# Conditioned adapter MLP feeding a gated leaky recurrence over time

A Trainium2 kernel in raw Bass, and a series of changes to it. Each change is traced through the code, then its result is given.

The sequence is cut into `NBLK` blocks of `TB` steps, and `each_block` runs two peeled blocks, a hardware loop over pairs of blocks, and the peeled last blocks on the sync, tensor, scalar and vector engines. While the engines run the recurrence of block `n`, `side_work` and `late_side_work` prepare blocks `n + 1` and `n + 2` and finish block `n - 1`. The tensor engine turns `x`, forms the MLP and gate sums in the PSUM banks `mlp` and `pre_gate`, and turns the outputs back, both turns going through the bank `turn`. The scalar engine evaluates the activations and copies, the vector engine does masking, scans and sums, and the sync queue loads `x` and stores `y_nat`. Counting semaphores such as `h_made`, `y_made`, `y_turned`, `y_copied` and `y_stored[p]` order the engines, and buffers that alternate by block parity `p` are reused two blocks later.

## The inputs

The reference program's inputs, by name, type and shape:

~~~text
x: float32 [32, 256, 256]
cond_1024: float32 [32, 256]
L0_cond_base_up: float32 [256, 256]
L0_cond_base_down: float32 [256, 256]
L0_cond_ln_gamma: float32 [256]
L0_cond_ln_beta: float32 [256]
L0_cond_W1: float32 [256, 256]
L0_cond_bias1: float32 [256]
L0_cond_W2: float32 [256, 8192]
L0_cond_bias2: float32 [8192]
L1_cond_W: float32 [256, 512]
L1_cond_b: float32 [256]
L1_cond_alpha: float32 [256]
~~~

## The kernel

This version passes the check below. Parts that the changes do not touch are left out, as marked.

~~~python
from contextlib import ExitStack
import concourse.bass as bass
from concourse import mybir
F32 = mybir.dt.float32
BF16 = mybir.dt.bfloat16
F16 = mybir.dt.float16
F32R = mybir.dt.float32r
ACT = mybir.ActivationFunctionType
ALU = mybir.AluOpType
AX = mybir.AxisListType
P = 128
EPS = 1e-5
GATE_BESIDE = {9: ((0, 1, "lh0"),), 10: ((0, 1, "lh1"),), 11: ((1, 1, "lh0"),), 12: ((1, 1, "lh1"),),
               13: ((0, 1, "hl0"),), 14: ((0, 1, "hl1"), (1, 1, "hl"), (0, 0, "hh")),
               15: ((0, 0, "lh"), (0, 0, "hl"), (1, 0, "hh"), (1, 0, "lh"), (1, 0, "hl"))}
GATE_ALONE = {9: ((0, 1, "lh"), (1, 1, "lh")), 10: ((0, 1, "hl"),), 11: ((1, 1, "hl"), (0, 0, "hh")),
              12: ((1, 0, "hh"), (0, 0, "lh")), 13: ((1, 0, "lh"), (0, 0, "hl")), 14: ((1, 0, "hl"),)}
WARM_UP = 20
VARIANCE = 6
def build(nc, x, cond, base_up, base_down, gamma, beta, W1, bias1, W2, bias2, W, b, alpha, out):
    B, T, D = x.shape
    C = D // P
    R = W2.shape[1] // (4 * D)
    TB = 512 // B
    NBLK = T // TB
    TOK = B * TB
    BG = P // R
    G = B // BG
    HALF = TOK // 2
    TILE_B = P // TB
    TILES = TOK // P
    assert C == 2 and G == 2 and TILES == 4 and NBLK % 2 == 0 and NBLK >= 6
    with ExitStack() as ctx:
        def sb(name, shape, dt=F32):
            return ctx.enter_context(nc.sbuf_tensor(name, shape, dt))
        def bank(name):
            return ctx.enter_context(nc.psum_tensor(name, [P, 512], F32))
        def sem(name):
            return ctx.enter_context(nc.semaphore(name))
        pre_gate = [[bank(f"pre_gate{p}{m}") for m in range(C)] for p in range(2)]
        mlp = [bank(f"mlp{m}") for m in range(C)]
        spare = bank("spare")
        turn = bank("turn")
        ident = sb("ident", [P, P])
# ... lines 45 to 104 left out
        s_pairs = sem("pairs_cleared")
        s_normed, s_cond = sem("conditioning_normed"), sem("conditioning_ready")
        s_hid0 = sem("adapter_hidden_ready")
        x_landed = [sem(f"x_landed{p}") for p in range(2)]
        y_stored = [sem(f"y_stored{p}") for p in range(2)]
        x_turned, x_copied = sem("x_turned"), sem("x_copied")
        y_turned, y_copied = sem("y_turned"), sem("y_copied")
        u_made, u_masked = sem("u_made"), sem("u_masked")
        v_made, v_masked = sem("v_made"), sem("v_masked")
        mid_made, hid_made = sem("mid_made"), sem("hid_made")
        mlp_made, z_made = sem("mlp_made"), sem("z_made")
        y_made = sem("y_made")
        x_hi_made, x_lo_made = sem("x_hi_made"), sem("x_lo_made")
        hid_hi_made, hid_lo_made = sem("hid_hi_made"), sem("hid_lo_made")
        z_hi_made, z_lo_made = sem("z_hi_made"), sem("z_lo_made")
        gate_in, gate_out = sem("gate_in"), sem("gate_out")
        pre_made = sem("pre_made")
        hi_made, h_made, lo_made = sem("hi_made"), sem("h_made"), sem("lo_made")
        leaked = sem("leaked")
        def wait(eng, s, value):
            if not isinstance(value, int) or value > 0:
                eng.wait_ge(s, value)
        def landed(n, p):
            return 8 * TILES * (n - p) + 16 * TILES
        def each_block(eng, body, peeled=2):
            for n in (0, 1):
                body(n, n, 0, n + 2 < NBLK, True, n >= 1)
            with eng.Fori(1, (NBLK - peeled) // 2) as i:
                for p in range(2):
                    body(2 * i + p, p, i, True, True, True)
            for n in range(NBLK - peeled, NBLK):
                body(n, n % 2, n // 2, n + 2 < NBLK, n + 1 < NBLK, True)
        block = ctx.enter_context(nc.Block())
        @block.sync
        def _(sp):
            def load_x(n, p):
                for q in range(TILES):
                    sp.dma_start(x_nat[:, p, q, :],
                                  x[q * TILE_B:(q + 1) * TILE_B, bass.ds(n * TB, TB), :]
                                  ).then_inc(x_landed[p], 16)
            def store_y(n, p, half):
                for q in (2 * half, 2 * half + 1):
                    sp.dma_start(out[q * TILE_B:(q + 1) * TILE_B, bass.ds(n * TB, TB), :],
                                 y_nat[:, p, q, :]).then_inc(y_stored[p], 16)
            def load_w2(stage, piece):
                view = W2.rearrange("(k p) (t g j n) -> k t j p g n", p=P, t=2, g=4, j=2)
                for k in range(C):
                    sp.dma_start(w2[:, stage, piece, k, :, :], view[k, 1 - stage, piece]
                                 ).then_inc(s_w2[2 * stage + piece][k], 16)
            sp.dma_start(cond_sb[:, :], cond).then_inc(s_x0, 16)
            load_x(0, 0)
            for i, v in enumerate((gamma, beta, bias1, alpha)):
                sp.dma_start(cols[:, i, :], v.rearrange("(c p) -> p c", p=P),
                             allow_slow_non_contiguous=True).then_inc(s_small, 16)
            load_x(1, 1)
            load_w2(0, 0)
            load_w2(0, 1)
            load_w2(1, 0)
            load_w2(1, 1)
            def body(n, p, i, front, mid, back):
                if not isinstance(n, int) or n + 3 < NBLK:
                    sp.wait_ge(x_turned, 2 * (n + 2))
                    load_x(n + 3, 1 - p)
                if back:
                    for half in range(2):
                        wait(sp, y_copied, 4 * (n - 1) + 2 * half + 2)
                        store_y(n - 1, 1 - p, half)
            sp.wait_ge(x_turned, 2)
            load_x(2, 0)
            each_block(sp, body, peeled=4)
            for half in range(2):
                sp.wait_ge(y_copied, 4 * (NBLK - 1) + 2 * half + 2)
                store_y(NBLK - 1, (NBLK - 1) % 2, half)
            for p in range(2):
                sp.wait_ge(y_stored[p], 16 * TILES * NBLK // 2)
        @block.gpsimd
        def _(pool):
            pool.memset(ident[:, :], 0.0).then_inc(s_ident, 1)
            pool.wait_ge(s_ident, 1)
            pool.affine_select(out=ident[:, :], in_=ident[:, :], compare_op=ALU.not_equal, fill=1.0,
                               base=0, pattern=[[-1, P]], channel_multiplier=1).then_inc(s_ident, 1)
            pool.dma_start(w_nat[:, :, :], W.rearrange("(c p) n -> p c n", p=P)).then_inc(s_w, 16)
            pool.dma_start(up_nat[:, :, :], base_up.rearrange("(c p) n -> p c n", p=P)).then_inc(s_base, 16)
            pool.dma_start(down[:, :, :], base_down.rearrange("(c p) n -> p c n", p=P)).then_inc(s_base, 16)
            pool.dma_start(w1[:, :, :], W1.rearrange("(c p) n -> p c n", p=P)).then_inc(s_w1, 16)
            pool.memset(mask[:, :, :], 1.0).then_inc(s_mask, 1)
            pool.wait_ge(s_mask, 1)
            for rows in (slice(0, P // 2), slice(P // 2, P)):
                pool.affine_select(out=mask[rows], in_=mask[rows], compare_op=ALU.is_ge, fill=0.0,
                                   base=0, pattern=[[-R, TILE_B], [0, TB]], channel_multiplier=1).then_inc(s_mask, 1)
            pool.wait_ge(s_mask, 3)
            for rows in (slice(0, P // 2), slice(P // 2, P)):
                pool.affine_select(out=mask[rows], in_=mask[rows], compare_op=ALU.is_ge, fill=0.0,
                                   base=R - 1, pattern=[[R, TILE_B], [0, TB]], channel_multiplier=-1).then_inc(s_mask, 1)
            pool.wait_ge(s_mask, 5)
            pool.memset(zp[:, :, :, :, :, 0].rearrange("p a c s b -> p (a c s b)"), 0.0).then_inc(s_pairs, 1)
        @block.tensor
        def _(pe):
            def turn_x(n, p, half):
                if half == 0:
                    pe.wait_ge(x_landed[p], landed(n, p))
                    wait(pe, x_copied, 4 * n)
                    wait(pe, x_hi_made, 4 * (n - 2))
                    wait(pe, y_copied, 4 * (n - 3))
                else:
                    pe.wait_ge(x_copied, 4 * n + 2)
                    wait(pe, x_hi_made, 4 * (n - 2) + 2 if not isinstance(n, int) or n >= 2 else 0)
                for c in range(C):
                    for q in range(2):
                        mm = pe.transpose(turn[:, (2 * c + q) * P:(2 * c + q + 1) * P],
                                          x_nat[:, p, 2 * half + q, c * P:(c + 1) * P], ident[:, :])
                mm.then_inc(x_turned, 1)
            def turn_y(n, p, half):
                pe.wait_ge(y_made, 4 * n + 2 * half + 2)
                if half == 0:
                    pe.wait_ge(x_copied, 4 * min(n + 4, NBLK) if isinstance(n, int) else 4 * (n + 4))
                    pe.wait_ge(x_hi_made, 4 * min(n + 2, NBLK - 2) if isinstance(n, int) else 4 * (n + 2))
                else:
                    pe.wait_ge(y_copied, 4 * n + 2)
                for q in range(2):
                    for c in range(C):
                        t0 = (2 * half + q) * P
                        mm = pe.transpose(turn[:, (2 * q + c) * P:(2 * q + c + 1) * P],
                                          yT[:, p, c, t0:t0 + P], ident[:, :])
                mm.then_inc(y_turned, 1)
            def project(q, src, g, made, bnk):
                for k in range(C):
                    for j in range(2):
                        t0, b0 = (2 * g + j) * P, (2 * g + j) * TILE_B
                        mm = pe.matmul(bnk[j * P // 2:(j + 1) * P // 2, g * P:(g + 1) * P],
                                       adapt[:, q, k, b0:b0 + TILE_B, :]
                                       .rearrange("p b r -> p (b r)"),
                                       src[:, k, t0:t0 + P], start=(k == 0), stop=(k == C - 1))
                if g == G - 1:
                    mm.then_inc(made, 1)
            def project_x(n, p, g, bnk=mlp[1]):
                if g == 0:
                    pe.wait_ge(x_copied, 4 * (n + 1))
                    if bnk is not spare:
                        pe.wait_ge(z_made, 4 * (n - 1) + 2)
                project(2, xT[:, p, :, :], g, u_made, bnk)
            def project_hid(n, g, bnk=mlp[0]):
                if g == 0:
                    pe.wait_ge(hid_made, 4 * (n + 1))
                    wait(pe, hid_hi_made, 4 * (n - 1) + 2 if bnk is not spare else 0)
                project(1, hid[:, :, :], g, v_made, bnk)
            def product(out_cols, weights, src, m, k, start=False, stop=False):
                return pe.matmul(out_cols, weights[:, k, m * P:(m + 1) * P], src, start=start, stop=stop,
                                 skip_group_check=True)
            def down_base_f32(p, m, k, bank):
                product(bank[:, :], down, xT[:, p, k, :], m, k, start=(k == 0))
            def up_base_f32(m, k):
                product(mlp[m][:, :], upT, hid[:, k, :], m, k, start=(k == 0))
            def parts_product(bank, w_hi, w_lo, src_hi, src_lo, m, k, part, opens):
                half = slice(0, TOK) if len(part) == 2 else slice(int(part[2]) * HALF, (int(part[2]) + 1) * HALF)
                product(bank[:, half], w_lo if part[:2] == "lh" else w_hi,
                        (src_lo if part[:2] == "hl" else src_hi)[:, half], m, k,
                        start=(opens and k == 0 and part in ("hh", "hh0")))
            def down_base(n, m, k, parts):
                for part in parts:
                    if part == "hh":
                        pe.wait_ge(x_hi_made, 4 * (n - 1))
                        if k == 0 and m == 0:
                            pe.wait_ge(z_made, 4 * n)
                        if k == 0 and m == 1:
                            pe.wait_ge(u_masked, 4 * (n + 1))
                    if part[:2] == "hl":
                        pe.wait_ge(x_lo_made, 4 * (n - 1))
                    parts_product(mlp[m], down_hi, down_lo, x_hi[:, k, :], x_lo[:, k, :], m, k, part, True)
            def up_base(n, m, k, parts):
                for part in parts:
                    if part == "hh" and k == 0:
                        pe.wait_ge(hid_hi_made, 4 * n)
                        if m == 0:
                            pe.wait_ge(v_masked, 4 * (n + 1))
                    if part[:2] == "hl":
                        pe.wait_ge(hid_lo_made, 4 * (n - 1) + 2 * (k + 1))
                    parts_product(mlp[m], up_hi, up_lo, hid_hi[:, k, :], hid_lo[:, k, :], m, k, part, True)
            def down_adapter(n, m, groups=(0, 1), banks=mlp):
                pe.wait_ge(u_masked, 4 * (n + 1))
                for g in groups:
                    mm = pe.matmul(banks[m][:, g * HALF:(g + 1) * HALF], b2T[:, g, m * P:(m + 1) * P],
                                   u_sb[:, g, :, :].rearrange("p j t -> p (j t)"), start=False, stop=(g == G - 1), skip_group_check=True)
                if G - 1 in groups:
                    mm.then_inc(mid_made, 1)
            def up_adapter(n, m, groups=(0, 1)):
                pe.wait_ge(v_masked, 4 * (n + 1))
                for g in groups:
                    mm = pe.matmul(mlp[m][:, g * HALF:(g + 1) * HALF], a1T[:, g, m * P:(m + 1) * P],
                                   v_sb[:, g, :, :].rearrange("p j t -> p (j t)"), start=False, stop=(g == G - 1), skip_group_check=True)
                if G - 1 in groups:
                    mm.then_inc(mlp_made, 1)
            def gate_bias(n, p, m):
                wait(pe, gate_out, 2 * TB * (n - 1))
                pe.matmul(pre_gate[p][m][:, :], b_part[:, m * P:(m + 1) * P], ones_bf[:, :],
                          start=True, stop=False, skip_group_check=True)
            def gate_z_f32(m, k, half, stop=False):
                pe.wait_ge(z_made, 4 - 2 * k)
                steps = slice(half * TB // 2, (half + 1) * TB // 2)
                return product(pre_gate[0][m][:, half * HALF:(half + 1) * HALF], wT[:, C:2 * C, :],
                               zp[:, 0, k, steps, :, 1].rearrange("p s b -> p (s b)"), m, k, stop=stop)
            def gate_z(n, p, m, k, parts):
                for part in parts:
                    if part[:2] == "hl":
                        pe.wait_ge(z_lo_made, 4 * n - 2 * k)
                    else:
                        pe.wait_ge(z_hi_made, 4 * n - 2 * k)
                    parts_product(pre_gate[p][m], wz_hi, wz_lo,
                                  z_hi[:, k, :, :].rearrange("p s b -> p (s b)"),
                                  z_lo[:, k, :, :].rearrange("p s b -> p (s b)"), m, k, part, False)
            def side_work(s, n, p, front, mid, back):
                q = 1 - p
                if front and s == 0:
                    turn_x(n + 2, p, 0)
                if front and s == 3:
                    turn_x(n + 2, p, 1)
                if mid and s == 0:
                    project_hid(n + 1, 0)
                if mid and s == 1:
                    project_hid(n + 1, 1)
                    up_base(n + 1, 1, 0, ("hh", "lh"))
                if mid and s == 2:
                    up_base(n + 1, 1, 0, ("hl",))
                    up_base(n + 1, 1, 1, ("hh", "lh", "hl0"))
                    gate_bias(n + 1, q, 0)
                if mid and s == 3:
                    up_base(n + 1, 1, 1, ("hl1",))
                    up_base(n + 1, 0, 0, ("hh", "lh"))
                if mid and s == 4:
                    up_adapter(n + 1, 1)
                    up_base(n + 1, 0, 0, ("hl0",))
                if mid and s == 5:
                    up_base(n + 1, 0, 0, ("hl1",))
                    up_base(n + 1, 0, 1, ("hh", "lh", "hl"))
                    gate_bias(n + 1, q, 1)
                if mid and s == 6:
                    up_adapter(n + 1, 0)
                if front and s == 7:
                    project_x(n + 2, p, 0)
                if back and s == 7:
                    turn_y(n - 1, q, 0)
                if front and s == 8:
                    project_x(n + 2, p, 1)
                if mid and s == 8:
                    gate_z(n + 1, q, 0, 1, ("hh",))
                    gate_z(n + 1, q, 1, 1, ("hh",))
                if front and s == 9:
                    down_base(n + 2, 0, 0, ("hh", "lh", "hl"))
                    down_base(n + 2, 0, 1, ("hh",))
                if front and s == 10:
                    down_base(n + 2, 0, 1, ("lh", "hl"))
                if back and s == 10:
                    turn_y(n - 1, q, 1)
                if front and s == 11:
                    down_base(n + 2, 1, 0, ("hh", "lh", "hl"))
                    down_base(n + 2, 1, 1, ("hh",))
                if front and s == 12:
                    down_adapter(n + 2, 0)
                if front and s == 13:
                    down_base(n + 2, 1, 1, ("lh", "hl"))
                    down_adapter(n + 2, 1, (0,))
                if front and s == 14:
                    down_adapter(n + 2, 1, (1,))
                if mid:
                    for m, k, part in (GATE_BESIDE if front else GATE_ALONE).get(s, ()):
                        gate_z(n + 1, q, m, k, (part,))
                if not back and s in (0, 1, 2, 3):
                    pe.wait_ge(gate_out, 2 * s + s % 2 + 1)
                    gate_z_f32(s % 2, s // 2, 1)
            def step(n, p, s):
                if not (isinstance(n, int) and n == 0 and s == 0):
                    done = 2 * (TB * n + s) - 2
                    for k in range(C):
                        pe.wait_ge(hi_made, done + k + 1)
                        for m in range(C):
                            for w in range(3):
                                pe.matmul(pre_gate[p][m][:, s * B:(s + 1) * B],
                                          wh_part[:, w, k, m * P:(m + 1) * P], h_hi[:, k, :],
                                          start=False, stop=False, skip_group_check=True)
                    for k in range(C):
                        pe.wait_ge(lo_made, done + k + 1)
                        for m in range(C):
                            for w in range(2):
                                mm = pe.matmul(pre_gate[p][m][:, s * B:(s + 1) * B],
                                               wh_part[:, w, k, m * P:(m + 1) * P], h_lo[:, k, :],
                                               start=False, stop=(k == C - 1 and w == 1),
                                               skip_group_check=True)
                            if k == C - 1:
                                mm.then_inc(gate_in, 1)
            def turned(dst, src, n_in=P):
                pe.transpose(dst, src, ident[0:n_in, 0:n_in]).then_inc(s_prep_pe, 1)
# ... lines 396 to 399 left out
            for i in range(2 * C):
# ... lines 401 to 404 left out
                if i % 2:
                    mm.then_inc(s_prep_pe, 1)
            pe.wait_ge(s_base, 32)
            for i in range(C):
                for j in range(C):
                    mm = pe.transpose(spare[:, (i * C + j) * P:(i * C + j + 1) * P],
                                      up_nat[:, j, i * P:(i + 1) * P], ident[:, :])
            mm.then_inc(s_prep_pe, 1)
            turn_x(0, 0, 0)
            pe.wait_ge(s_normed, 1)
# ... lines 415 to 427 left out
            def make_adapters(stage, piece):
                for k in range(C):
                    pe.wait_ge(s_w2[2 * stage + piece][k], 16)
                    for g in range(4):
                        mm = pe.matmul(pre_gate[0][piece][g * B:(g + 1) * B, :], hidT0[:, k, :],
                                       w2[:, stage, piece, k, g, :],
                                       start=(k == 0), stop=(k == C - 1), tile_position=(0, g * B))
                mm.then_inc(s_wgen, 1)
            def turn_adapters(stage, banks):
                pe.wait_ge(s_wcopy, 2 * (stage + 1))
                if stage == 1:
                    pe.wait_ge(u_masked, 8)
                wv = w_all[:, stage, :].rearrange("p (d r) -> p d r", r=R)
                for rh in range(2):
                    for r in range(4):
                        mm = pe.transpose(banks[rh][:, r * P:(r + 1) * P], wv[:, :, 4 * rh + r], ident[:, :])
                    mm.then_inc(s_wturn, 1)
            def turn_rows(stage, q, bnk):
                pe.wait_ge(s_adapt, 2 * (stage + 1))
                for g in range(G):
                    for c in range(C):
                        c0 = (g * C + c) * P
                        mm = pe.transpose(bnk[:, c0:c0 + P],
                                          adapt[:, q, c, g * BG:(g + 1) * BG, :].rearrange("p b r -> p (b r)"),
                                          ident[:, :])
                mm.then_inc(s_rows_ps, 1)
            pe.wait_ge(x_copied, 4)
            for m in range(C):
# ... lines 456 to 500 left out
            for k in (1, 0):
                for m in range(C):
                    mm = gate_z_f32(m, k, 0, stop=(k == 0))
                    if k == 0:
                        mm.then_inc(gate_in, 1)
            def body(n, p, i, front, mid, back):
                for s in range(TB):
                    step(n, p, s)
                    side_work(s, n, p, front, mid, back)
            pe.wait_ge(s_parts, 3)
            each_block(nc.tensor, body)
            turn_y(NBLK - 1, (NBLK - 1) % 2, 0)
            turn_y(NBLK - 1, (NBLK - 1) % 2, 1)
        @block.scalar
        def _(act):
            def copy_x(n, p, half, c):
                if c == 0:
                    act.wait_ge(x_turned, 2 * n + half + 1)
                    wait(act, z_made, 4 * (n - 1))
                act.activation(xT[:, p, c, half * HALF:(half + 1) * HALF],
                               turn[:, c * HALF:(c + 1) * HALF], ACT.Copy).then_inc(x_copied, 1)
            def copy_x_hi(n, half, c):
                if half == 0 and c == 0:
                    wait(act, mid_made, 2 * n if not isinstance(n, int) or n > 2 else 0)
                act.activation(x_hi[:, c, half * HALF:(half + 1) * HALF],
                               turn[:, c * HALF:(c + 1) * HALF], ACT.Copy).then_inc(x_hi_made, 1)
            def gelu_hi_piece(n, m, half, banks=mlp):
                c0 = half * HALF
                act.activation(hid_hi[:, m, c0:c0 + HALF], banks[m][:, c0:c0 + HALF],
                               ACT.Gelu).then_inc(hid_hi_made, 1)
            def z_hi_piece(n, p, m, g):
                act.wait_ge(z_made, 4 * n + 2 * (1 - m) + g + 1)
                bs = slice(g * BG, (g + 1) * BG)
                act.activation(z_hi[:, m, :, bs], zp[:, p, m, :, bs, 1], ACT.Copy).then_inc(z_hi_made, 1)
            def copy_y(n, p, half, q):
                if q == 0:
                    act.wait_ge(y_turned, 2 * n + half + 1)
                    if half == 0:
                        wait(act, y_stored[p], 8 * TILES * (n - p))
                act.activation(y_nat[:, p, 2 * half + q, :], turn[:, q * D:(q + 1) * D],
                               ACT.Copy).then_inc(y_copied, 1)
            def gelu_piece(n, m, half, banks=mlp):
                if half == 0:
                    act.wait_ge(mid_made, 2 * n + m + 1)
                c0 = half * HALF
                act.activation(hid[:, m, c0:c0 + HALF], banks[m][:, c0:c0 + HALF],
                               ACT.Gelu).then_inc(hid_made, 1)
            def step(n, p, s):
                t2 = 2 * (TB * n + s)
                for c in range(C):
                    act.wait_ge(gate_in, t2 + c + 1)
                    act.activation(gl[:, c, :, 0], pre_gate[p][c][:, s * B:(s + 1) * B],
                                   ACT.Tanh, scale=0.5).then_inc(gate_out, 1)
                for c in range(C):
                    act.wait_ge(pre_made, t2 + c + 1)
                    act.activation(h_hi[:, c, :], pre[c][:, :, 1], ACT.Tanh).then_inc(hi_made, 1)
                    act.activation(h_all[:, p, c, s, :], pre[c][:, :, 1], ACT.Tanh).then_inc(h_made, 1)
            def side_work(s, n, p, front, mid, back):
                q = 1 - p
                for i in range(2):
                    if mid and back and s == 0:
                        gelu_hi_piece(n + 1, 1, i)
                    if front and s in (1, 4):
                        copy_x(n + 2, p, s // 4, i)
                    if front and s in (2, 5):
                        copy_x_hi(n + 2, s // 5, i)
                    if mid and s in (7, 9):
                        z_hi_piece(n + 1, q, 1 - s // 9, i)
                    if back and s in (8, 11):
                        copy_y(n - 1, q, s // 11, i)
                    if front and s in (13, 15):
                        gelu_piece(n + 2, s // 15, i)
                    if front and s == 14:
                        gelu_hi_piece(n + 2, 0, i)
# ... lines 575 to 588 left out
            for m in range(C):
                last = act.activation(hidT0[:, m, :], pre_gate[1][1][:, m * B:(m + 1) * B], ACT.Gelu,
                                      bias=cols[:, 2, m:m + 1])
            last.then_inc(s_hid0, 1)
            def copy_adapters(stage):
                act.wait_ge(s_wgen, 2 * stage + 1)
                act.activation(w_all[:, stage, 0:512], pre_gate[0][0][:, :], ACT.Copy).then_inc(s_wcopy, 1)
# ... lines 596 to 607 left out
            act.wait_ge(v_made, 1)
            act.wait_ge(mid_made, 4)
            for m in range(C):
                for half in range(2):
                    gelu_piece(1, m, half, pre_gate[1])
                    gelu_hi_piece(1, m, half, pre_gate[1])
            def body(n, p, i, front, mid, back):
                wait(act, y_made, 4 * (n - 1))
                for s in range(TB):
                    step(n, p, s)
                    side_work(s, n, p, front, mid, back)
            each_block(nc.scalar, body)
            for half in range(2):
                for q in range(2):
                    copy_y(NBLK - 1, (NBLK - 1) % 2, half, q)
        @block.vector
        def _(dve):
            def mask_piece(n, made, masked, dst, bnk, g, j):
                if g == 0 and j == 0:
                    dve.wait_ge(made, n + 1)
                rows = slice(j * P // 2, (j + 1) * P // 2)
                dve.tensor_tensor(dst[rows, g, j, :], bnk[rows, g * P:(g + 1) * P],
                                  mask[rows, :, :].rearrange("p b s -> p (b s)"), ALU.mult).then_inc(masked, 1)
            def y_piece(n, p, g, c):
                if g == 0 and c == 0:
                    dve.wait_ge(h_made, 2 * TB * (n + 1))
                    wait(dve, y_turned, 2 * (n - 1))
                bs = slice(g * BG, (g + 1) * BG)
                dve.scalar_tensor_tensor(
                    yT[:, p, c, g * HALF:(g + 1) * HALF].rearrange("p (b s) -> p b s", b=BG),
                    zp[:, p, c, :, bs, 1].rearrange("p s b -> p b s"), 2.0,
                    h_all[:, p, c, :, bs].rearrange("p s b -> p b s"), ALU.mult, ALU.add).then_inc(y_made, 1)
            def z_piece(n, p, m, g):
                if g == 0:
                    dve.wait_ge(mlp_made, 2 * n + 2 - m)
                    if m == 1:
                        wait(dve, y_made, 4 * (n - 1))
                c0 = g * HALF
                dve.scalar_tensor_tensor(
                    zp[:, p, m, :, g * BG:(g + 1) * BG, 1].rearrange("p s b -> p b s"),
                    mlp[m][:, c0:c0 + HALF].rearrange("p (b s) -> p b s", b=BG), 0.5,
                    xT[:, p, m, c0:c0 + HALF].rearrange("p (b s) -> p b s", b=BG),
                    ALU.mult, ALU.add).then_inc(z_made, 1)
            def lo_part(dst, full, hi, made):
                dve.tensor_tensor(dst, full, hi.bitcast(F32), ALU.subtract).then_inc(made, 1)
            def x_lo_piece(n, p, half, c):
                dve.wait_ge(x_hi_made, 4 * (n - 2) + 2 * half + c + 1)
                cols_ = slice(half * HALF, (half + 1) * HALF)
                lo_part(x_lo[:, c, cols_], xT[:, p, c, cols_], x_hi[:, c, cols_], x_lo_made)
            def hid_lo_piece(n, m, half):
                dve.wait_ge(hid_hi_made, 4 * (n - 1) + 2 * m + half + 1)
                cols_ = slice(half * HALF, (half + 1) * HALF)
                lo_part(hid_lo[:, m, cols_], hid[:, m, cols_], hid_hi[:, m, cols_], hid_lo_made)
            def z_lo_piece(n, p, m, g):
                dve.wait_ge(z_hi_made, 4 * (n - 1) + 2 * (1 - m) + g + 1)
                bs = slice(g * BG, (g + 1) * BG)
                lo_part(z_lo[:, m, :, bs], zp[:, p, m, :, bs, 1], z_hi[:, m, :, bs], z_lo_made)
            def leak_h(c, state, p, s):
                dve.scalar_tensor_tensor(gl[:, c, :, 1], state, leak_col[:, c:c + 1],
                                         zp[:, p, c, s, :, 1], ALU.mult, ALU.add).then_inc(leaked, 1)
            def step(n, p, s, front, mid, back):
                t = TB * n + s
                for c in range(C):
                    dve.wait_ge(gate_out, 2 * t + c + 1)
                    dve.wait_ge(leaked, 2 * t + c + 1)
                    dve.tensor_tensor_scan(pre[c][:, :, :].rearrange("p b j -> p (b j)"),
                                           zp[:, p, c, s, :, :].rearrange("p b j -> p (b j)"),
                                           gl[:, c, :, :].rearrange("p b j -> p (b j)"),
                                           0.0, ALU.mult, ALU.add).then_inc(pre_made, 1)
                side_work(s, n, p, front, mid, back)
                for c in range(C):
                    dve.wait_ge(h_made, 2 * t + c + 1)
                    dve.tensor_tensor(h_lo[:, c, :], h_all[:, p, c, s, :], h_hi[:, c, :],
                                      ALU.subtract).then_inc(lo_made, 1)
                if not (isinstance(n, int) and t == T - 1):
                    if s == TB - 1:
                        dve.wait_ge(z_made, 4 * (n + 2))
                    for c in range(C):
                        leak_h(c, h_all[:, p, c, s, :], *((p, s + 1) if s < TB - 1 else (1 - p, 0)))
            def side_work(s, n, p, front, mid, back):
                q = 1 - p
                if back and s == 0:
                    y_piece(n - 1, q, 0, 0)
                if mid and s == 1:
                    hid_lo_piece(n + 1, 1, 0)
                if mid and s == 2:
                    for j in range(2):
                        mask_piece(n + 1, v_made, v_masked, v_sb, mlp[0], 0, j)
                if back and s in (3, 4):
                    y_piece(n - 1, q, 1, s - 3)
                if mid and s in (5, 6):
                    z_piece(n + 1, q, 1, s - 5)
                if mid and s == 7:
                    z_piece(n + 1, q, 0, 0)
                if mid and s == 8:
                    z_lo_piece(n + 1, q, 1, 0)
                if front and s == 9:
                    for j in range(2):
                        mask_piece(n + 2, u_made, u_masked, u_sb, mlp[1], 0, j)
                if mid and s in (11, 12):
                    z_lo_piece(n + 1, q, 0, s - 11)
                if front and s == 15:
                    hid_lo_piece(n + 2, 0, 0)
            def late_side_work(s, n, p, front, mid, back):
                q = 1 - p
                if back and s == 0:
                    y_piece(n - 1, q, 0, 1)
                if mid and s == 1:
                    hid_lo_piece(n + 1, 1, 1)
                if mid and s == 2:
                    for j in range(2):
                        mask_piece(n + 1, v_made, v_masked, v_sb, mlp[0], 1, j)
                if front and s in (3, 4):
                    x_lo_piece(n + 2, p, 0, s - 3)
                if front and s in (5, 6):
                    x_lo_piece(n + 2, p, 1, s - 5)
                if mid and s == 7:
                    z_piece(n + 1, q, 0, 1)
                if mid and s == 8:
                    z_lo_piece(n + 1, q, 1, 1)
                if front and s == 9:
                    for j in range(2):
                        mask_piece(n + 2, u_made, u_masked, u_sb, mlp[1], 1, j)
                if front and s == 15:
                    hid_lo_piece(n + 2, 0, 1)
            chain = [0]
            def link(ins):
                chain[0] += 1
                ins.then_inc(s_dve, 1)
                dve.wait_ge(s_dve, chain[0])
# ... lines 738 to 746 left out
            link(dve.reciprocal(stat[:, 4:5], stat[:, 3:4]))
            dve.tensor_scalar(cond_n[:, :], cond_n[:, :], stat[:, 4:5], None, ALU.mult).then_inc(s_normed, 1)
            dve.wait_ge(s_prep_pe, 2)
            dve.tensor_copy(wT[:, 0:C, :].rearrange("p c n -> p (c n)"), pre_gate[0][0][:, :]).then_inc(s_prep_ev, 1)
            dve.tensor_scalar(wT[:, C:2 * C, :].rearrange("p c n -> p (c n)"), pre_gate[0][1][:, :], 2.0, None,
                              ALU.mult).then_inc(s_prep_ev, 1)
            dve.wait_ge(s_prep_pe, 3)
            dve.tensor_copy(upT[:, :, :].rearrange("p c n -> p (c n)"), spare[:, :]).then_inc(s_prep_ev, 1)
# ... lines 755 to 757 left out
            for c in range(C):
                last = dve.tensor_scalar(cT[:, c, :], pre_gate[1][0][:, (C + c) * B:(C + c + 1) * B],
                                         cols[:, 0, c:c + 1], cols[:, 1, c:c + 1], ALU.mult, ALU.add)
            last.then_inc(s_cond, 1)
            link(dve.memset(ones_bf[:, :], 1.0))
            link(dve.memset(u_sb[:, :, :, :].rearrange("p g j t -> p (g j t)"), 0.0))
# ... lines 764 to 783 left out
            def copy_adapters(stage):
                dve.wait_ge(s_wgen, 2 * stage + 2)
                dve.tensor_copy(w_all[:, stage, 512:1024], pre_gate[0][1][:, :]).then_inc(s_wcopy, 1)
            def add_bias2(stage, banks):
                q0 = 2 - 2 * stage
                for rh in range(2):
                    dve.wait_ge(s_wturn, 2 * stage + rh + 1)
                    r0 = 4 * rh
                    dve.tensor_tensor(
                        adapt[:, q0:q0 + 2, :, :, r0:r0 + 4].rearrange("p q c b r -> p (q c) b r"),
                        banks[rh][:, :].rearrange("p (r e b) -> p e b r", r=4, b=B),
                        biasT[:, q0:q0 + 2, :, r0:r0 + 4].rearrange("p q c (o r) -> p (q c) o r", o=1)
                        .broadcast_to([P, 2 * C, B, 4]), ALU.add).then_inc(s_adapt, 1)
            copy_adapters(0)
            dve.wait_ge(s_bias2, 16)
# ... lines 799 to 813 left out
                    z_piece(0, 0, m, g)
            for half in range(2):
                hid_lo_piece(1, 0, half)
            dve.wait_ge(s_pairs, 1)
            dve.wait_ge(z_made, 4)
            for c in range(C):
                leak_h(c, condT[:, c, :], 0, 0)
            def body(n, p, i, front, mid, back):
                for s in range(TB):
                    step(n, p, s, front, mid, back)
                    late_side_work(s, n, p, front, mid, back)
            each_block(nc.vector, body)
            for g in range(G):
                for c in range(C):
                    y_piece(NBLK - 1, (NBLK - 1) % 2, g, c)
_INS = ["x", "cond_1024", "L0_cond_base_up", "L0_cond_base_down", "L0_cond_ln_gamma", "L0_cond_ln_beta",
        "L0_cond_W1", "L0_cond_bias1", "L0_cond_W2", "L0_cond_bias2", "L1_cond_W", "L1_cond_b",
        "L1_cond_alpha"]
def kernel(**inputs):
    import numpy as np
    import concourse.bacc as bacc
    from concourse.bass_utils import run_bass_kernel_spmd
    nc = bacc.Bacc("TRN2", target_bir_lowering=False, num_devices=1)
    arrays, args = {}, []
    for name in _INS:
        a = np.ascontiguousarray(inputs[name])
        arrays[f"in_{name}"] = a
        args.append(nc.dram_tensor(f"in_{name}", a.shape, mybir.dt.from_np(a.dtype), kind="ExternalInput").ap())
    shape = inputs["x"].shape
    args.append(nc.dram_tensor("out_0", shape, F32, kind="ExternalOutput").ap())
# ... lines 844 to 847 left out
~~~

## The check

Each version is built for the chip and then run in the instruction-level simulator with its race detector on. The run must end, and the outputs must be finite and agree with the reference within bounds. A version can fail by a data race (a PSUM bank conflict among them), a semaphore race, a deadlock, NaN or inf, wrong values, a read of memory that it has not written, or a refusal by the build. The simulator fills memory that was never written with NaN and refuses most reads of bytes that still belong to an earlier tile.

## Change 1, to the kernel above

This one passes the check and is taken as given; some later changes start from it.

~~~diff
--- before.py
+++ after.py
@@ -628,15 +628,17 @@
                 rows = slice(j * P // 2, (j + 1) * P // 2)
                 dve.tensor_tensor(dst[rows, g, j, :], bnk[rows, g * P:(g + 1) * P],
                                   mask[rows, :, :].rearrange("p b s -> p (b s)"), ALU.mult).then_inc(masked, 1)
-            def y_piece(n, p, g, c):
+            def add_y(n, p, g, c, s0=0, s1=TB):
                 if g == 0 and c == 0:
-                    dve.wait_ge(h_made, 2 * TB * (n + 1))
+                    dve.wait_ge(h_made, 2 * (TB * n + s1))
                     wait(dve, y_turned, 2 * (n - 1))
                 bs = slice(g * BG, (g + 1) * BG)
-                dve.scalar_tensor_tensor(
-                    yT[:, p, c, g * HALF:(g + 1) * HALF].rearrange("p (b s) -> p b s", b=BG),
-                    zp[:, p, c, :, bs, 1].rearrange("p s b -> p b s"), 2.0,
-                    h_all[:, p, c, :, bs].rearrange("p s b -> p b s"), ALU.mult, ALU.add).then_inc(y_made, 1)
+                return dve.scalar_tensor_tensor(
+                    yT[:, p, c, g * HALF:(g + 1) * HALF].rearrange("p (b s) -> p b s", b=BG)[:, :, s0:s1],
+                    zp[:, p, c, s0:s1, bs, 1].rearrange("p s b -> p b s"), 2.0,
+                    h_all[:, p, c, s0:s1, bs].rearrange("p s b -> p b s"), ALU.mult, ALU.add)
+            def y_piece(n, p, g, c):
+                add_y(n, p, g, c).then_inc(y_made, 1)
             def z_piece(n, p, m, g):
                 if g == 0:
                     dve.wait_ge(mlp_made, 2 * n + 2 - m)
~~~

## Change 2, on top of change 1

~~~diff
--- before.py
+++ after.py
@@ -29,6 +29,7 @@
     HALF = TOK // 2
     TILE_B = P // TB
     TILES = TOK // P
+    EARLY = 3 * TB // 4 - 1
     assert C == 2 and G == 2 and TILES == 4 and NBLK % 2 == 0 and NBLK >= 6
     with ExitStack() as ctx:
         def sb(name, shape, dt=F32):
@@ -114,6 +115,7 @@
         mid_made, hid_made = sem("mid_made"), sem("hid_made")
         mlp_made, z_made = sem("mlp_made"), sem("z_made")
         y_made = sem("y_made")
+        last_copied = sem("last_copied")
         x_hi_made, x_lo_made = sem("x_hi_made"), sem("x_lo_made")
         hid_hi_made, hid_lo_made = sem("hid_hi_made"), sem("hid_lo_made")
         z_hi_made, z_lo_made = sem("z_hi_made"), sem("z_lo_made")
@@ -172,9 +174,10 @@
             sp.wait_ge(x_turned, 2)
             load_x(2, 0)
             each_block(sp, body, peeled=4)
-            for half in range(2):
-                sp.wait_ge(y_copied, 4 * (NBLK - 1) + 2 * half + 2)
-                store_y(NBLK - 1, (NBLK - 1) % 2, half)
+            sp.wait_ge(y_copied, 4 * (NBLK - 1) + 2)
+            store_y(NBLK - 1, (NBLK - 1) % 2, 0)
+            sp.wait_ge(last_copied, 2)
+            store_y(NBLK - 1, (NBLK - 1) % 2, 1)
             for p in range(2):
                 sp.wait_ge(y_stored[p], 16 * TILES * NBLK // 2)
         @block.gpsimd
@@ -214,17 +217,17 @@
                         mm = pe.transpose(turn[:, (2 * c + q) * P:(2 * c + q + 1) * P],
                                           x_nat[:, p, 2 * half + q, c * P:(c + 1) * P], ident[:, :])
                 mm.then_inc(x_turned, 1)
-            def turn_y(n, p, half):
+            def turn_y(n, p, half, bnk=turn):
                 pe.wait_ge(y_made, 4 * n + 2 * half + 2)
                 if half == 0:
                     pe.wait_ge(x_copied, 4 * min(n + 4, NBLK) if isinstance(n, int) else 4 * (n + 4))
                     pe.wait_ge(x_hi_made, 4 * min(n + 2, NBLK - 2) if isinstance(n, int) else 4 * (n + 2))
-                else:
+                elif bnk is turn:
                     pe.wait_ge(y_copied, 4 * n + 2)
                 for q in range(2):
                     for c in range(C):
                         t0 = (2 * half + q) * P
-                        mm = pe.transpose(turn[:, (2 * q + c) * P:(2 * q + c + 1) * P],
+                        mm = pe.transpose(bnk[:, (2 * q + c) * P:(2 * q + c + 1) * P],
                                           yT[:, p, c, t0:t0 + P], ident[:, :])
                 mm.then_inc(y_turned, 1)
             def project(q, src, g, made, bnk):
@@ -510,7 +513,7 @@
             pe.wait_ge(s_parts, 3)
             each_block(nc.tensor, body)
             turn_y(NBLK - 1, (NBLK - 1) % 2, 0)
-            turn_y(NBLK - 1, (NBLK - 1) % 2, 1)
+            turn_y(NBLK - 1, (NBLK - 1) % 2, 1, mlp[0])
         @block.scalar
         def _(act):
             def copy_x(n, p, half, c):
@@ -617,9 +620,8 @@
                     step(n, p, s)
                     side_work(s, n, p, front, mid, back)
             each_block(nc.scalar, body)
-            for half in range(2):
-                for q in range(2):
-                    copy_y(NBLK - 1, (NBLK - 1) % 2, half, q)
+            for q in range(2):
+                copy_y(NBLK - 1, (NBLK - 1) % 2, 0, q)
         @block.vector
         def _(dve):
             def mask_piece(n, made, masked, dst, bnk, g, j):
@@ -712,6 +714,8 @@
                     hid_lo_piece(n + 2, 0, 0)
             def late_side_work(s, n, p, front, mid, back):
                 q = 1 - p
+                if not mid and s in (11, 12, 13, 14):
+                    add_y(n, p, (s - 11) // 2, s % 2 ^ 1, 0, EARLY)
                 if back and s == 0:
                     y_piece(n - 1, q, 0, 1)
                 if mid and s == 1:
@@ -825,9 +829,13 @@
                     step(n, p, s, front, mid, back)
                     late_side_work(s, n, p, front, mid, back)
             each_block(nc.vector, body)
+            last, p = NBLK - 1, (NBLK - 1) % 2
             for g in range(G):
                 for c in range(C):
-                    y_piece(NBLK - 1, (NBLK - 1) % 2, g, c)
+                    add_y(last, p, g, c, EARLY, TB).then_inc(y_made, 1)
+            dve.wait_ge(y_turned, 2 * NBLK)
+            for q in range(2):
+                dve.tensor_copy(y_nat[:, p, 2 + q, :], mlp[0][:, q * D:(q + 1) * D]).then_inc(last_copied, 1)
 _INS = ["x", "cond_1024", "L0_cond_base_up", "L0_cond_base_down", "L0_cond_ln_gamma", "L0_cond_ln_beta",
         "L0_cond_W1", "L0_cond_bias1", "L0_cond_W2", "L0_cond_bias2", "L1_cond_W", "L1_cond_b",
         "L1_cond_alpha"]
~~~

The last block's outputs are partly summed early, and its second half is transposed into `mlp[0]` and copied to `y_nat` by the vector engine. Two things are to be checked: whether the `tensor_copy` into `y_nat` is ordered after the earlier stores that read those bytes, and whether the final `y_made` increments cover the early `add_y` writes that `turn_y` reads.

`store_y` reads `y_nat[:, p, q, :]` by DMA and adds 16 to `y_stored[p]` per tile, 64 per block. NBLK is even, so the last block has p = 1, and blocks 1, 3, ..., NBLK - 3 used that buffer before: 32 * (NBLK - 2) in all. `copy_y` waits for exactly that count on the scalar engine.

The new `tensor_copy` runs on the vector engine behind `dve.wait_ge(y_turned, 2 * NBLK)`. The `turn_y` that supplies it writes `mlp[0]`, so `elif bnk is turn` skips the `y_copied` wait; both final `turn_y` calls hang on `y_made`, and the first also on `x_copied` and `x_hi_made`, none raised by the last `copy_y`. The newest `y_stored[1]` wait behind them is block NBLK - 3's own, 32 * (NBLK - 4). That block's stores of tiles 2 and 3 may still be reading the bytes that the copy overwrites: a data race.

The early `add_y` calls cover steps 0 to 10 (`EARLY` is 11), the final ones steps 11 to 15 with `y_made`. Here step 15's scans stand between on the same in-order queue, and the first final call waits for the `h_made` that follows them. This place holds.

Verdict: it fails with a data race.

Result: the version failed with a data race.

~~~text
RaceCondition: Single-core race (core 0)
WRITE(w2) without proper synchronization with prior op READ(w2) that updates y_stored1 to 432, but this WRITE only waited on y_stored1 >= 384. The prior op is SDMA packets on HWDGE queue of SP (qSPDynamicHW) engines 0,1,2,3,4,5,6,7 (#131 on engine 0).
Prior Instruction I-242 :  SP DMACopy wait:S[y_copied]>=56 out=[dt.float32@out_0_set+1101824:[[65536, 8], [256, 16], [1, 256]]] in=[dt.float32@w2_set+3584:[[16384, 128], [1, 1], [1, 256]]] queue=qSPDynamicHW mode=Copy oob_is_err=True cce_op=AluOpType.bypass single_packet=False ant_dge_precooked=False  update:S[y_stored1]+=16
Current Instruction I-7023 : DVE TensorCopy wait:S[y_turned]>=32 out=[dt.float32@w2_set+3584:[[16384, 128], [1, 256]]] in=[dt.float32@mlp0_set:[[512, 128], [1, 256]]]  update:S[last_copied]++1
~~~

## Change 3, on top of change 1

~~~diff
--- before.py
+++ after.py
@@ -29,6 +29,7 @@
     HALF = TOK // 2
     TILE_B = P // TB
     TILES = TOK // P
+    EARLY = 3 * TB // 4 - 1
     assert C == 2 and G == 2 and TILES == 4 and NBLK % 2 == 0 and NBLK >= 6
     with ExitStack() as ctx:
         def sb(name, shape, dt=F32):
@@ -114,6 +115,7 @@
         mid_made, hid_made = sem("mid_made"), sem("hid_made")
         mlp_made, z_made = sem("mlp_made"), sem("z_made")
         y_made = sem("y_made")
+        last_copied = sem("last_copied")
         x_hi_made, x_lo_made = sem("x_hi_made"), sem("x_lo_made")
         hid_hi_made, hid_lo_made = sem("hid_hi_made"), sem("hid_lo_made")
         z_hi_made, z_lo_made = sem("z_hi_made"), sem("z_lo_made")
@@ -172,9 +174,10 @@
             sp.wait_ge(x_turned, 2)
             load_x(2, 0)
             each_block(sp, body, peeled=4)
-            for half in range(2):
-                sp.wait_ge(y_copied, 4 * (NBLK - 1) + 2 * half + 2)
-                store_y(NBLK - 1, (NBLK - 1) % 2, half)
+            sp.wait_ge(y_copied, 4 * (NBLK - 1) + 2)
+            store_y(NBLK - 1, (NBLK - 1) % 2, 0)
+            sp.wait_ge(last_copied, 2)
+            store_y(NBLK - 1, (NBLK - 1) % 2, 1)
             for p in range(2):
                 sp.wait_ge(y_stored[p], 16 * TILES * NBLK // 2)
         @block.gpsimd
@@ -214,17 +217,17 @@
                         mm = pe.transpose(turn[:, (2 * c + q) * P:(2 * c + q + 1) * P],
                                           x_nat[:, p, 2 * half + q, c * P:(c + 1) * P], ident[:, :])
                 mm.then_inc(x_turned, 1)
-            def turn_y(n, p, half):
+            def turn_y(n, p, half, bnk=turn):
                 pe.wait_ge(y_made, 4 * n + 2 * half + 2)
                 if half == 0:
                     pe.wait_ge(x_copied, 4 * min(n + 4, NBLK) if isinstance(n, int) else 4 * (n + 4))
                     pe.wait_ge(x_hi_made, 4 * min(n + 2, NBLK - 2) if isinstance(n, int) else 4 * (n + 2))
-                else:
+                elif bnk is turn:
                     pe.wait_ge(y_copied, 4 * n + 2)
                 for q in range(2):
                     for c in range(C):
                         t0 = (2 * half + q) * P
-                        mm = pe.transpose(turn[:, (2 * q + c) * P:(2 * q + c + 1) * P],
+                        mm = pe.transpose(bnk[:, (2 * q + c) * P:(2 * q + c + 1) * P],
                                           yT[:, p, c, t0:t0 + P], ident[:, :])
                 mm.then_inc(y_turned, 1)
             def project(q, src, g, made, bnk):
@@ -510,7 +513,7 @@
             pe.wait_ge(s_parts, 3)
             each_block(nc.tensor, body)
             turn_y(NBLK - 1, (NBLK - 1) % 2, 0)
-            turn_y(NBLK - 1, (NBLK - 1) % 2, 1)
+            turn_y(NBLK - 1, (NBLK - 1) % 2, 1, mlp[0])
         @block.scalar
         def _(act):
             def copy_x(n, p, half, c):
@@ -617,9 +620,8 @@
                     step(n, p, s)
                     side_work(s, n, p, front, mid, back)
             each_block(nc.scalar, body)
-            for half in range(2):
-                for q in range(2):
-                    copy_y(NBLK - 1, (NBLK - 1) % 2, half, q)
+            for q in range(2):
+                copy_y(NBLK - 1, (NBLK - 1) % 2, 0, q)
         @block.vector
         def _(dve):
             def mask_piece(n, made, masked, dst, bnk, g, j):
@@ -712,6 +714,8 @@
                     hid_lo_piece(n + 2, 0, 0)
             def late_side_work(s, n, p, front, mid, back):
                 q = 1 - p
+                if not mid and s in (11, 12, 13, 14):
+                    add_y(n, p, (s - 11) // 2, s % 2 ^ 1, 0, EARLY)
                 if back and s == 0:
                     y_piece(n - 1, q, 0, 1)
                 if mid and s == 1:
@@ -825,9 +829,14 @@
                     step(n, p, s, front, mid, back)
                     late_side_work(s, n, p, front, mid, back)
             each_block(nc.vector, body)
+            last, p = NBLK - 1, (NBLK - 1) % 2
             for g in range(G):
                 for c in range(C):
-                    y_piece(NBLK - 1, (NBLK - 1) % 2, g, c)
+                    add_y(last, p, g, c, EARLY, TB).then_inc(y_made, 1)
+            dve.wait_ge(y_stored[p], 8 * TILES * (last - p))
+            dve.wait_ge(y_turned, 2 * NBLK)
+            for q in range(2):
+                dve.tensor_copy(y_nat[:, p, 2 + q, :], mlp[0][:, q * D:(q + 1) * D]).then_inc(last_copied, 1)
 _INS = ["x", "cond_1024", "L0_cond_base_up", "L0_cond_base_down", "L0_cond_ln_gamma", "L0_cond_ln_beta",
         "L0_cond_W1", "L0_cond_bias1", "L0_cond_W2", "L0_cond_bias2", "L1_cond_W", "L1_cond_b",
         "L1_cond_alpha"]
~~~

The last block's outputs are partly summed early, and its second half goes through `mlp[0]` to a vector copy that first waits on `y_stored[p]`. Two things are to be checked: whether `8 * TILES * (last - p)` counts every earlier store from that `y_nat` buffer, and whether `mlp[0]` has no pending reader when `turn_y` writes it.

Each store adds 16 to `y_stored[p]`, four per block. The last block is odd, so `last - p` is NBLK - 2 and the wait is 32 * (NBLK - 2): the (NBLK - 2) / 2 earlier odd blocks at 64 each (for NBLK = 6, blocks 1 and 3, 128). The Trainium skill's DMA page warns that a later DMA on a shared semaphore can fill such a count. Here block `last`'s first stores need `y_copied` at `4 * (NBLK - 1) + 2`, which `copy_y` supplies only after waiting for the same `y_stored` count, so the count means all earlier stores have landed.

The last reader of `mlp[0]` is `z_piece(n + 1, q, 0, 1)` at step 7 of block NBLK - 2. It raises `z_made` to 4 * NBLK, the last `z_hi_piece` waits for that, and the tensor engine's `gate_z` with k = 0 waits for `z_hi_made` at 4 * (NBLK - 1). Block NBLK - 1 has neither `front` nor `mid`, so `mlp[0]` is free for `turn_y`.

The copies read columns `q * D` to `(q + 1) * D` after the last transpose's `y_turned`, and their two increments meet SP's `last_copied` wait of 2.

Verdict: it passes the check.

Result: the version passed the check.

## Change 4, on top of change 3

~~~diff
--- before.py
+++ after.py
@@ -513,7 +513,7 @@
             pe.wait_ge(s_parts, 3)
             each_block(nc.tensor, body)
             turn_y(NBLK - 1, (NBLK - 1) % 2, 0)
-            turn_y(NBLK - 1, (NBLK - 1) % 2, 1, mlp[0])
+            turn_y(NBLK - 1, (NBLK - 1) % 2, 1)
         @block.scalar
         def _(act):
             def copy_x(n, p, half, c):
~~~

The last `turn_y` call drops its `mlp[0]` argument, so it uses the default bank `turn` and the wait on `y_copied`. Two things are to be checked: whether the bank that this `turn_y` writes is the one that the final `tensor_copy` into `y_nat` reads, and whether `y_copied` reaches `4 * (NBLK - 1) + 2` before `turn` is overwritten.

The final vector copies read `mlp[0][:, q * D:(q + 1) * D]` and write `y_nat[:, p, 2 + q, :]`. The edited call leaves `bnk=turn`, so its four transposes of the last block's second half land in `turn`. They raise `y_turned` to 2 * NBLK and the vector wait opens, yet `mlp[0]` was last written by `up_adapter(n + 1, 0)` at step 6 of block NBLK - 2; block NBLK - 1 has neither `front` nor `mid`. The bank therefore holds MLP sums with channels on partitions and tokens in columns. Those go into `y_nat`, where tokens belong on partitions and 256 output channels in columns.

With `bnk is turn` the tensor engine waits for `y_copied` at `4 * (NBLK - 1) + 2`. The scalar engine's two `copy_y` calls for half 0 raise it from `4 * (NBLK - 1)` to that value without needing half 1, so `turn` is overwritten only after both reads, and nothing blocks.

After `last_copied` reaches 2, SP stores tiles 2 and 3. With `TILE_B` = 8 these are batches 16 to 31, whose last 16 steps come out as wrong values.

Verdict: it gives wrong values.

Result: the version gave wrong values.

~~~text
output 0 (32, 256, 256): relative error 2.395e-01 (under 2e-2 is asked for); farthest at (17, 252, 194): 3987.716064453125 for -90.84268951416016
~~~
